# A change to a kernel

A Trainium2 kernel in Tile. Each change is traced through the code before it is run; then its result is given, and at the end why.

## The inputs

From the reference program:

~~~python
kernel_name = 'mk_prb_d1_jaxref_r4_c800f6'
_drawn_inputs = setup_inputs
def setup_inputs(seed: int=0):
    np.random.seed(seed)
    _w = jnp.asarray
    def _L0_attn_setup():
        import jax, jax.numpy as jnp
        import numpy as np
        B, S, D = (2, 512, 256)
        N_HEADS, N_KV_HEADS = (16, 4)
        HEAD_DIM = D // N_HEADS
        KV_GROUPS = N_HEADS // N_KV_HEADS
        ROPE_BASE = 10000.0
        def _apply_rope(t, cos, sin):
            t1, t2 = jnp.split(t, 2, axis=-1)
            return jnp.concatenate([t1 * cos - t2 * sin, t1 * sin + t2 * cos], axis=-1)
        key = jax.random.key(seed)
        ks = jax.random.split(key, 5)
        s = 0.02
        return {'x': jax.random.normal(ks[0], (B, S, D), dtype=jnp.float32), 'wq': jax.random.normal(ks[1], (D, D), dtype=jnp.float32) * s, 'wk': jax.random.normal(ks[2], (D, N_KV_HEADS * HEAD_DIM), dtype=jnp.float32) * s, 'wv': jax.random.normal(ks[3], (D, N_KV_HEADS * HEAD_DIM), dtype=jnp.float32) * s, 'wo': jax.random.normal(ks[4], (D, D), dtype=jnp.float32) * s}
    _L0_attn_in = _L0_attn_setup()
    def _L0_ffn_setup():
        import jax, jax.numpy as jnp
        import numpy as np
        B, N, D = (4, 512, 256)
        SPARSITY = 0.01
        key = jax.random.key(seed)
        k1, k2, k3 = jax.random.split(key, 3)
        x = jax.random.normal(k1, (B, N, D), dtype=jnp.float32)
        spatial = jax.random.normal(k2, (D, D), dtype=jnp.float32) * 0.02
        freq = jnp.fft.fft(spatial, axis=-1)
        k = int(D * SPARSITY)
        mag = jnp.abs(freq)
        kth = jax.lax.top_k(mag, k)[0][:, -1:]
        w_sparse = jnp.where(mag >= kth, freq, 0.0 + 0j)
        bias = jax.random.normal(k3, (D,), dtype=jnp.float32) * 0.01
        return {'x': x, 'w_freq_real': jnp.real(w_sparse).astype(jnp.float32), 'w_freq_imag': jnp.imag(w_sparse).astype(jnp.float32), 'bias': bias}
    _L0_ffn_in = _L0_ffn_setup()
    _d = {'L0_attn_x': _L0_attn_in['x'], 'L0_attn_wq': _L0_attn_in['wq'], 'L0_attn_wk': _L0_attn_in['wk'], 'L0_attn_wv': _L0_attn_in['wv'], 'L0_attn_wo': _L0_attn_in['wo'], 'L0_ffn_w_freq_real': _L0_ffn_in['w_freq_real'], 'L0_ffn_w_freq_imag': _L0_ffn_in['w_freq_imag'], 'L0_ffn_bias': _L0_ffn_in['bias']}
    _x0 = _d['L0_attn_x']
    _d['L0_attn_x'] = jax.random.normal(jax.random.fold_in(jax.random.key(seed), 1), (2, 2048, 256), dtype=_x0.dtype)
    del _x0
    return _d
def setup_inputs(seed=0):
    import zlib
    import numpy as np
    out = dict(_drawn_inputs(seed))
    spreads = {}
    factors = {'L0_attn_wq': 8.0,
     'L0_attn_wk': 8.0,
     'L0_attn_wv': 8.0,
     'L0_attn_wo': 8.0,
     'L0_ffn_bias': 27.383}
    for name, (base, spread) in spreads.items():
        noise = np.random.default_rng([zlib.crc32(name.encode()), seed]).standard_normal(out[name].shape)
        drawn = base * np.exp(spread * noise) if base else spread * noise
        out[name] = jnp.asarray(drawn.astype(out[name].dtype))
    for name, factor in factors.items():
        out[name] = (out[name] * factor).astype(out[name].dtype)
    return out
~~~

## The kernel

This version passes the check below.

~~~python
from contextlib import ExitStack
import numpy as np
import concourse.bass as bass
import concourse.tile as tile
from concourse import mybir
from concourse.masks import make_identity
from concourse._compat import with_exitstack
F32 = mybir.dt.float32
BF16 = mybir.dt.bfloat16
AF = mybir.ActivationFunctionType
ALU = mybir.AluOpType
AX = mybir.AxisListType
PSUM = bass.MemoryType.PSUM
P = 128
EPS = 1e-5
NEG = -1e30
@with_exitstack
def tile_attn_plus_spectral_ffn(
    ctx: ExitStack,
    tc: tile.TileContext,
    x: bass.AP,
    wq: bass.AP,
    wk: bass.AP,
    wv: bass.AP,
    wo: bass.AP,
    w_re: bass.AP,
    w_im: bass.AP,
    bias: bass.AP,
    rope: bass.AP,
    dft: bass.AP,
    out: bass.AP,
):
    nc = tc.nc
    _, S, D = x.shape
    B = x.shape[0]
    DH = 16
    HALF = DH // 2
    NKV = wk.shape[1] // DH
    NH = D // DH
    NG = NH // NKV
    KVD = NKV * DH
    QD = 32
    SB = 512
    NI = SB // P
    NJ = S // SB
    NK = D // P
    SCALE = DH ** -0.5
    NC = NK + 1
    HP = P // 2
    QPART = "hhmhmlm"
    KPART = "hmhlmhl"
    KC = DH * len(QPART)
    KA = KC + 3
    blocks = [(b, j) for j in range(NJ) for b in range(B)]
    NB = len(blocks)
    at_block = {bj: n for n, bj in enumerate(blocks)}
    const = ctx.enter_context(tc.tile_pool(name="const", bufs=1))
    work = ctx.enter_context(tc.tile_pool(name="work", bufs=1))
    ps_st = ctx.enter_context(tc.tile_pool(name="ps_st", bufs=3, space=PSUM))
    ps_s = ctx.enter_context(tc.tile_pool(name="ps_s", bufs=2, space=PSUM))
    ps_av = ctx.enter_context(tc.tile_pool(name="ps_av", bufs=1, space=PSUM))
    def pair_bank(name, dt=F32):
        return ps_s.tile([P, 2, SB * 4 // mybir.dt.size(dt)], dt, tag="s", name=name)
    order = ctx.enter_context(tc.manual_schedule())
    def block_rows(n):
        b, j = blocks[n]
        return x[b, j * SB : (j + 1) * SB, :].rearrange("(i p) d -> p i d", p=P)
    xt = {}
    def load_x(n):
        xt[n] = work.tile([P, NI, D], F32, tag="xt", bufs=2, name=f"xt{n}")
        nc.sync.dma_start(out=xt[n], in_=block_rows(n))
    load_x(0)
    wk_sb = const.tile([P, NK, KVD], F32, name="wk_sb")
    nc.scalar.dma_start(out=wk_sb, in_=wk.rearrange("(c p) n -> p c n", p=P))
    wq_sb = const.tile([P, NK, D], F32, name="wq_sb")
    nc.scalar.dma_start(out=wq_sb, in_=wq.rearrange("(c p) n -> p c n", p=P))
    trig = const.tile([P, S // P, 3, HALF], F32, name="trig")
    nc.sync.dma_start(out=trig, in_=rope.rearrange("p (t k d) -> p t k d", k=3, d=HALF))
    wv_sb = const.tile([P, NK, KVD], F32, name="wv_sb")
    nc.scalar.dma_start(out=wv_sb, in_=wv.rearrange("(c p) n -> p c n", p=P))
    load_x(1)
    ident = const.tile([P, P], F32, name="ident")
    make_identity(nc, ident)
    neg_half = const.tile([P, NI], F32, name="neg_half")
    nc.gpsimd.memset(neg_half, -0.5)
    spec = {}
    for name, src, tag, bufs in (
        ("wre", w_re, "att", 2), ("dc", dft[0], "att", 2),
        ("wim", w_im, "attT", 1), ("ds", dft[1], "avs", 2),
    ):
        spec[name] = work.tile([P, NK, D], F32, tag=tag, bufs=bufs, name=name)
        nc.gpsimd.dma_start(out=spec[name], in_=src.rearrange("(c p) n -> p c n", p=P))
    wo_sb = const.tile([P, NK, D], F32, name="wo_sb")
    nc.gpsimd.dma_start(out=wo_sb, in_=wo.rearrange("(c p) n -> p c n", p=P))
    bias_sb = const.tile([P, D], F32, name="bias_sb")
    nc.gpsimd.dma_start(out=bias_sb, in_=bias.partition_broadcast(P))
    ident_h = const.tile([P, P], BF16, name="ident_h")
    nc.vector.tensor_copy(ident_h, ident)
    masks = []
    for name, sign in (("mask", 1), ("mask_t", -1)):
        m = const.tile([P, P], BF16, tag=name, name=name)
        nc.gpsimd.memset(m, 0.0)
        nc.gpsimd.affine_select(
            out=m, in_=m, pattern=[[-sign, P]], compare_op=ALU.is_ge, fill=NEG, base=0,
            channel_multiplier=sign,
        )
        masks.append(m)
    mask, mask_t = masks
    rstd, shift = {}, {}
    def row_stats(n):
        mv = work.tile([P, NI, 2], F32, tag="mv", bufs=2, name=f"mv{n}")
        for i in range(NI):
            st = work.tile([P, 6], F32, tag="bn", bufs=3, name=f"bn{n}_{i}")
            nc.vector.bn_stats(st, xt[n][:, i, :])
            nc.vector.bn_aggr(mv[:, i, :], st)
        rstd[n] = work.tile([P, NI], F32, tag="rs", bufs=2, name=f"rs{n}")
        nc.gpsimd.tensor_scalar(rstd[n], mv[:, :, 1], EPS, None, ALU.add)
        nc.gpsimd.tensor_tensor(rstd[n], rstd[n], neg_half, ALU.pow)
        shift[n] = work.tile([P, NI], F32, tag="sh", bufs=2, name=f"sh{n}")
        nc.vector.scalar_tensor_tensor(
            shift[n], mv[:, :, 0], -1.0, rstd[n], ALU.mult, ALU.mult
        )
    wp = const.tile([P, NK, NC, P], F32, name="wp")
    def order_weights():
        for f in range(2):
            cols = slice(f * HP, (f + 1) * HP)
            nc.scalar.copy(
                wp[:, :, NK, cols].rearrange("p k (e h) -> p k e h", h=NKV),
                wk_sb.rearrange("p k (h e) -> p k e h", h=NKV),
            )
        for f in range(2):
            cols = slice(f * HP, (f + 1) * HP)
            for k in range(NK):
                nc.scalar.copy(
                    wp[:, k, 0:NK, cols].rearrange("p c (e h) -> p c e h", h=NKV),
                    wq_sb[:, k, :].rearrange("p (c f h e) -> p f c e h", c=NK, f=2, h=NKV)[:, f],
                )
    cs = const.tile([P, NJ, 2, SB], F32, name="cs")
    def rotary_table(j):
        ex = []
        def expand():
            for a in range(2):
                ex.append(work.tile([P, NI, P], F32, tag="raw", bufs=3, name=f"trx{j}_{a}"))
            for f in range(2):
                for a, e, k in ((0, 0, 0), (0, 1, 0), (1, 0, 2), (1, 1, 1)):
                    at = f * HP + e * QD
                    nc.vector.tensor_copy(
                        ex[a][:, :, at : at + QD].rearrange("p i (d h) -> p i d h", h=NKV),
                        trig[:, j * NI : (j + 1) * NI, k, :]
                        .unsqueeze(3)
                        .to_broadcast([P, NI, HALF, NKV]),
                    )
        def turn():
            ps = pair_bank(f"ps_tr{j}")
            for i in range(NI):
                for a in range(2):
                    nc.tensor.transpose(ps[:, a, i * P : (i + 1) * P], ex[a][:, i, :], ident)
            nc.scalar.copy(cs[:, j, :, :], ps)
        return expand, turn
    mff = const.tile([P, NK, D], F32, name="mff")
    def spectral_matrix():
        wre, wim, dc, ds_ = (spec[k] for k in ("wre", "wim", "dc", "ds"))
        neg_s = work.tile([P, NK, D], F32, tag="xr", bufs=3, name="neg_s")
        at_ = work.tile([P, NK, D], F32, tag="xr", bufs=3, name="at_")
        et_ = work.tile([P, NK, D], F32, tag="xr", bufs=3, name="et_")
        nc.gpsimd.tensor_scalar(neg_s, ds_, -1.0, None, ALU.mult)
        pieces = []
        def left(o, dst, parts):
            cols = slice(o * P, (o + 1) * P)
            ps = pair_bank(f"ps_ff{o}")[:, 0, :D]
            for a, (w, f) in enumerate(parts):
                for c in range(NK):
                    nc.tensor.matmul(
                        ps, w[:, c, cols], f[:, c, :],
                        start=(a == 0 and c == 0), stop=(a == 1 and c == NK - 1),
                    )
            nc.scalar.mul(dst[:, o, :], ps, 1.0 / D)
        def right(r):
            cols = slice(r * P, (r + 1) * P)
            ps = pair_bank(f"ps_mff{r}")[:, 0, :D]
            for a, (w, f) in enumerate(((at_, dc), (et_, neg_s))):
                for c in range(NK):
                    nc.tensor.matmul(
                        ps, w[:, c, cols], f[:, c, :],
                        start=(a == 0 and c == 0), stop=(a == 1 and c == NK - 1),
                    )
            nc.scalar.copy(mff[:, r, :], ps)
        for o in range(NK):
            pieces.append(lambda o=o: left(o, at_, ((wre, dc), (wim, ds_))))
            pieces.append(lambda o=o: left(o, et_, ((wim, dc), (wre, neg_s))))
        for r in range(NK):
            pieces.append(lambda r=r: right(r))
        return pieces
    xnT, va, kst, qst = {}, {}, {}, {}
    def project(n):
        b, j = blocks[n]
        eng = nc.vector if n == 0 else nc.gpsimd
        raw, sw, part = {}, {}, {}
        def norm():
            for i in range(NI):
                eng.tensor_scalar(
                    xt[n][:, i, :], xt[n][:, i, :], rstd[n][:, i : i + 1], shift[n][:, i : i + 1],
                    ALU.mult, ALU.add,
                )
            va[n] = const.tile([P, NI, NKV, QD], F32, tag=f"va{n}", name=f"va{n}")
            nc.gpsimd.memset(va[n], 1.0)
            kst[n] = const.tile([P, NKV, SB], BF16, tag=f"kst{n}", name=f"kst{n}")
            nc.gpsimd.memset(kst[n][96:P, :, :], 1.0)
        def transpose_x():
            xnT[n] = work.tile([P, NK, SB], F32, tag="xnT", bufs=3, name=f"xnT{n}")
            ps = pair_bank(f"ps_x{n}")
            for c in range(NK):
                for i in range(NI):
                    nc.tensor.transpose(
                        ps[:, c, i * P : (i + 1) * P], xt[n][:, i, c * P : (c + 1) * P], ident
                    )
            if n == 0:
                nc.scalar.copy(xnT[n][:, 0, :], ps[:, 0, :])
                nc.vector.tensor_copy(xnT[n][:, 1, :], ps[:, 1, :])
            else:
                nc.scalar.copy(xnT[n], ps)
        def features(c):
            ps = pair_bank(f"ps_q{n}_{c}")[:, 0, :]
            for k in range(NK):
                nc.tensor.matmul(
                    ps, wp[:, k, c, :], xnT[n][:, k, :], start=(k == 0), stop=(k == NK - 1)
                )
            raw[c] = work.tile([P, SB], F32, tag="raw", bufs=3, name=f"raw{n}_{c}")
            nc.scalar.copy(raw[c], ps)
            sw[c] = work.tile([P, SB], F32, tag="sw", bufs=3, name=f"sw{n}_{c}")
            for at in range(0, P, HP):
                one, two = slice(at, at + QD), slice(at + QD, at + HP)
                nc.sync.dma_start(out=sw[c][one, :], in_=raw[c][two, :])
                nc.sync.dma_start(out=sw[c][two, :], in_=raw[c][one, :])
        def proj_v():
            ps = pair_bank(f"ps_v{n}")[:, 0, :]
            pv = ps[:, : NI * KVD].rearrange("p (i n) -> p i n", i=NI)
            for i in range(NI):
                for k in range(NK):
                    nc.tensor.matmul(
                        pv[:, i, :], xnT[n][:, k, i * P : (i + 1) * P], wv_sb[:, k, :],
                        start=(k == 0), stop=(k == NK - 1),
                    )
            nc.scalar.copy(va[n][:, :, :, 0:DH], pv.rearrange("p i (h d) -> p i h d", d=DH))
        def queue(f):
            if n == 0:
                return (nc.scalar, nc.gpsimd)[f] if f is not None else nc.sync
            return nc.sync
        def stack(c, a_part):
            src = part[c][:, "hml".index(a_part), :]
            for a in range(len(QPART)):
                rows = slice(a * DH, (a + 1) * DH)
                if c == NK:
                    if KPART[a] == a_part:
                        queue(None).dma_start(out=kst[n][rows, :, :], in_=src[0:HP, :])
                elif QPART[a] == a_part:
                    for f in range(2):
                        q = queue(f if c == 0 else None)
                        q.dma_start(
                            out=qst[n, 2 * c + f][rows, :, :], in_=src[f * HP : (f + 1) * HP, :]
                        )
        def rotate(c):
            ra = work.tile([P, SB], F32, tag="ra", bufs=1, name=f"ra{n}_{c}")
            eng.tensor_tensor(ra, raw[c], cs[:, j, 0, :], ALU.mult)
            eng.tensor_tensor(sw[c], sw[c], cs[:, j, 1, :], ALU.mult)
            eng.tensor_tensor(raw[c], ra, sw[c], ALU.add)
        def split(c):
            if c < NK:
                for g in (2 * c, 2 * c + 1):
                    qst[n, g] = work.tile([P, NKV, SB], BF16, tag="qst", bufs=8, name=f"qst{n}_{g}")
            part[c] = work.tile([P, 3, SB], BF16, tag="part", bufs=3, name=f"part{n}_{c}")
            ra = work.tile([P, SB], F32, tag="ra", bufs=1, name=f"rb{n}_{c}")
            eng.tensor_copy(part[c][:, 0, :], raw[c])
            stack(c, "h")
            eng.tensor_tensor(ra, raw[c], part[c][:, 0, :], ALU.subtract)
            eng.tensor_copy(part[c][:, 1, :], ra)
            stack(c, "m")
            eng.tensor_tensor(part[c][:, 2, :], ra, part[c][:, 1, :], ALU.subtract)
            stack(c, "l")
        return {
            "norm": norm, "x": transpose_x, "v": proj_v,
            **{f"proj{c}": (lambda c=c: features(c)) for c in range(NC)},
            **{f"rot{c}": (lambda c=c: rotate(c)) for c in range(NC)},
            **{f"split{c}": (lambda c=c: split(c)) for c in range(NC)},
        }
    units = [(n, g) for n in range(NB) for g in range(NG)]
    def maxima(n, g):
        b, j = blocks[n]
        t = {}
        slots = []
        def row_max(i, k, pr):
            if "mx" not in t:
                t["mx"] = work.tile([P, NI, NKV, NJ], F32, tag="mx", bufs=3, name=f"mx{n}_{g}")
            wd = SB if k < j else (i + 1) * P
            ps = pair_bank(f"sm{n}_{g}_{i}_{k}_{pr}")
            for e in range(2):
                h = 2 * pr + e
                nc.tensor.matmul(
                    ps[:, e, :wd],
                    qst[n, g][0:KC, h, i * P : (i + 1) * P],
                    kst[at_block[b, k]][0:KC, h, :wd],
                    start=True, stop=(k < j),
                )
                if k == j:
                    nc.tensor.matmul(
                        ps[:, e, wd - P : wd], ident_h, mask, start=False, stop=True
                    )
            nc.vector.tensor_reduce(
                t["mx"][:, i, 2 * pr : 2 * pr + 2, k], ps[:, :, :wd], AX.X, ALU.max
            )
        def parts():
            nm = work.tile([P, NI, NKV], F32, tag="nm", bufs=2, name=f"nm{n}_{g}")
            nc.vector.tensor_reduce(
                nm, t["mx"][:, :, :, : j + 1], AX.X, ALU.max, negate=True
            )
            t["np"] = work.tile([P, NI, 3, NKV], BF16, tag="np", bufs=2, name=f"np{n}_{g}")
            nc.vector.tensor_copy(t["np"][:, :, 0, :], nm)
            nc.vector.tensor_tensor(nm, nm, t["np"][:, :, 0, :], ALU.subtract)
            nc.vector.tensor_copy(t["np"][:, :, 1, :], nm)
            nc.vector.tensor_tensor(t["np"][:, :, 2, :], nm, t["np"][:, :, 1, :], ALU.subtract)
        def spread():
            ps = pair_bank(f"ps_m{n}_{g}", BF16)
            for i in range(NI):
                nc.tensor.transpose(
                    ps[0 : 3 * NKV, 0, i * P : (i + 1) * P],
                    t["np"][:, i, :, :].rearrange("p a h -> p (a h)"),
                    ident_h,
                )
            mt = work.tile([3 * NKV, SB], BF16, tag="mt", bufs=2, name=f"mt{n}_{g}")
            nc.scalar.copy(mt, ps[0 : 3 * NKV, 0, :SB])
            nc.scalar.dma_start(out=qst[n, g][KC:KA, :, :], in_=mt)
        for i in range(NI):
            for k in range(j + 1):
                for pr in range(NKV // 2):
                    slots.append(lambda i=i, k=k, pr=pr: row_max(i, k, pr))
        return slots, parts, spread
    es, av = {}, {}
    def scores(u, t, pr):
        n, g = units[u]
        b, j = blocks[n]
        kb = kst[at_block[b, t // NI]]
        kc = (t % NI) * P
        lo = max(0, t - j * NI) * P
        es[u, t, pr] = work.tile([P, 2, SB], F32, tag="es", bufs=6, name=f"es{u}_{t}_{pr}")
        for e in range(2):
            h = 2 * pr + e
            ps = ps_st.tile([P, SB], F32, tag="st", name=f"st{u}_{t}_{h}")
            nc.tensor.matmul(
                ps[:, lo:], kb[0:KA, h, kc : kc + P], qst[n, g][0:KA, h, lo:],
                start=True, stop=(t < j * NI),
            )
            if t >= j * NI:
                nc.tensor.matmul(ps[:, lo : lo + P], ident_h, mask_t, start=False, stop=True)
            nc.scalar.activation(es[u, t, pr][:, e, lo:], ps[:, lo:], AF.Exp, scale=SCALE)
    def values(u, t):
        n, g = units[u]
        b, j = blocks[n]
        nt = (j + 1) * NI
        if t == 0:
            av[u] = ps_av.tile([P, SB], F32, tag="av", name=f"av{u}")
        lo = max(0, t - j * NI) * P
        for h in range(NKV):
            nc.tensor.matmul(
                av[u][QD * h : QD * (h + 1), lo:],
                va[at_block[b, t // NI]][:, t % NI, h, :],
                es[u, t, h // 2][:, h % 2, lo:],
                start=(t == 0), stop=(t == nt - 1),
            )
    att, attT, avs = {}, {}, {}
    def take(u):
        avs[u] = work.tile([P, SB], F32, tag="avs", bufs=2, name=f"avs{u}")
        nc.scalar.copy(avs[u], av[u])
    def divide(u):
        n, g = units[u]
        if g == 0:
            att[n] = work.tile([P, NI, NG, NKV, DH], F32, tag="att", bufs=2, name=f"att{n}")
        ps = pair_bank(f"ps_a{u}")[:, 0, :].rearrange("p (i h e) -> p i h e", i=NI, h=NKV)
        for i in range(NI):
            nc.tensor.transpose(
                ps[:, i, :, :].rearrange("p h e -> p (h e)"), avs[u][:, i * P : (i + 1) * P], ident
            )
        rc = work.tile([P, NI, NKV], F32, tag="rc", bufs=2, name=f"rc{u}")
        nc.vector.reciprocal(rc, ps[:, :, :, DH])
        nc.vector.tensor_tensor(
            att[n][:, :, g], ps[:, :, :, 0:DH],
            rc.unsqueeze(3).to_broadcast([P, NI, NKV, DH]), ALU.mult,
        )
    def turn_back(n, c):
        if c == 0:
            attT[n] = work.tile([P, NK, SB], F32, tag="attT", bufs=1, name=f"attT{n}")
        ps = pair_bank(f"ps_t{n}_{c}")[:, 0, :]
        for i in range(NI):
            nc.tensor.transpose(
                ps[:, i * P : (i + 1) * P],
                att[n][:, i, 2 * c : 2 * c + 2].rearrange("p g h e -> p (g h e)"), ident,
            )
        nc.scalar.copy(attT[n][:, c, :], ps)
    xr = {}
    def residual(n, r):
        b, j = blocks[n]
        xr[n, r] = work.tile([P, 2, D], F32, tag="xr", bufs=3, name=f"xr{n}_{r}")
        at = j * SB + 2 * r * P
        nc.sync.dma_start(
            out=xr[n, r], in_=x[b, at : at + 2 * P, :].rearrange("(i p) d -> p i d", p=P)
        )
        nc.gpsimd.tensor_tensor(
            xr[n, r], xr[n, r], bias_sb.unsqueeze(1).to_broadcast([P, 2, D]), ALU.add
        )
    def output(n, i):
        b, j = blocks[n]
        r, e = divmod(i, 2)
        po = pair_bank(f"po{n}_{i}")[:, 0, :D]
        cols = slice(i * P, (i + 1) * P)
        pairs = [(xnT[n][:, c, cols], mff[:, c, :]) for c in range(NK)]
        pairs += [(attT[n][:, c, cols], wo_sb[:, c, :]) for c in range(NK)]
        for a, (lhs, rhs) in enumerate(pairs):
            nc.tensor.matmul(po, lhs, rhs, start=(a == 0), stop=(a == len(pairs) - 1))
        nc.vector.tensor_tensor(xr[n, r][:, e, :], po, xr[n, r][:, e, :], ALU.add)
        if e == 1:
            at = j * SB + 2 * r * P
            nc.sync.dma_start(
                out=out[b, at : at + 2 * P, :].rearrange("(i p) d -> p i d", p=P), in_=xr[n, r]
            )
    LEAD = 1.3
    LAG = 2
    steps = [(u, t) for u, (n, g) in enumerate(units) for t in range((blocks[n][1] + 1) * NI)]
    first = {}
    for at, (u, t) in enumerate(steps):
        first.setdefault(u, at)
    first[len(units)] = len(steps)
    todo = {}
    def when(at, what):
        todo.setdefault(at, []).append(what)
    def step_at(units_done):
        u = min(max(units_done, 0.0), float(len(units)))
        k = min(int(u), len(units) - 1)
        return first[k] + (u - k) * (first[k + 1] - first[k])
    made = [maxima(n, g) for n, g in units]
    a_list, a_upto = [], [0]
    for u, (slots, parts, spread) in enumerate(made):
        for k, s in enumerate(slots):
            a_list.append(s)
            if u and k == 1:
                a_list.append(made[u - 1][2])
        a_list.append(parts)
        a_upto.append(len(a_list))
    a_list.append(made[-1][2])
    a_upto[-1] = len(a_list)
    def a_target(units_done):
        u = min(units_done, float(len(units)))
        k = min(int(u), len(units) - 1)
        return int(a_upto[k] + (u - k) * (a_upto[k + 1] - a_upto[k]))
    p = [project(n) for n in range(NB)]
    def run(n, *names):
        for name in names:
            p[n][name]()
    done = 0
    def run_a(upto):
        nonlocal done
        while done < upto:
            a_list[done]()
            done += 1
    K, Q0, Q1 = NK, 0, 1
    row_stats(0)
    order_weights()
    run(0, "norm")
    expand, turn = rotary_table(0)
    expand()
    run(0, "x", f"proj{K}")
    turn()
    run(0, f"proj{Q0}")
    row_stats(1)
    run(1, "norm")
    run(0, f"rot{K}", f"split{K}", f"proj{Q1}", f"rot{Q0}", f"split{Q0}", "v")
    run(0, f"rot{Q1}", f"split{Q1}")
    load_x(2)
    fill = [p[1][name] for name in ("x", f"proj{K}", f"proj{Q0}", f"proj{Q1}", "v")]
    fill.append(lambda: run(1, *[f"{w}{c}" for c in (K, Q0, Q1) for w in ("rot", "split")]))
    fill += spectral_matrix()
    fill.pop(0)()
    fill.pop(0)()
    first_a = a_target(LEAD)
    for k in range(first_a):
        run_a(k + 1)
        if k % 2 and fill:
            fill.pop(0)()
    for what in fill:
        what()
    PLAN = (
        (16, "stats"), (15, "norm"), (12, "x"), (11, f"proj{K}"), (10, f"proj{Q0}"),
        (10, f"rot{K}"), (10, f"split{K}"), (9, f"proj{Q1}"), (8, "v"), (8, f"rot{Q0}"),
        (7, f"split{Q0}"), (5, f"rot{Q1}"), (4, f"split{Q1}"),
    )
    for n in range(2, NB):
        at = int(step_at(NG * n - LEAD - 0.2))
        p[n]["stats"] = lambda n=n: row_stats(n)
        if n > 2:
            when(max(0, at - 22), lambda n=n: load_x(n))
        if n % B == 0:
            expand, turn = rotary_table(n // B)
            when(at - 18, expand)
            when(at - 15, turn)
        for ahead, name in PLAN:
            when(at - ahead, p[n][name])
    for u, (n, g) in enumerate(units):
        end = first[u + 1]
        when(end + LAG - 1, lambda u=u: take(u))
        when(end + LAG, lambda u=u: divide(u))
        if g % 2:
            when(end + LAG + 2, lambda n=n, c=g // 2: turn_back(n, c))
        if g == NG - 1:
            for r in range(NI // 2):
                when(end + LAG - 4 + r, lambda n=n, r=r: residual(n, r))
            for i in range(NI):
                when(end + LAG + 3 + i, lambda n=n, i=i: output(n, i))
    last = max(max(todo), len(steps) + LAG)
    for at in range(last + 1):
        if at < len(steps):
            u, t = steps[at]
            frac = u + (t + 1) / (first[u + 1] - first[u])
            upto = a_target(frac + LEAD)
            scores(u, t, 0)
        if 0 <= at - LAG < len(steps):
            values(*steps[at - LAG])
        if at < len(steps):
            scores(u, t, 1)
            run_a(upto)
        for what in todo.get(at, []):
            what()
_INS = [
    "L0_attn_x", "L0_attn_wq", "L0_attn_wk", "L0_attn_wv", "L0_attn_wo",
    "L0_ffn_w_freq_real", "L0_ffn_w_freq_imag", "L0_ffn_bias",
]
def _rope_table(s, half):
    freq = np.float32(1.0) / np.float32(10000.0) ** (
        np.arange(half, dtype=np.float32) / np.float32(half)
    )
    ang = (np.arange(s, dtype=np.float32)[:, None] * freq[None, :]).astype(np.float64)
    t = np.stack([np.cos(ang), np.sin(ang), -np.sin(ang)], axis=1).astype(np.float32)
    return np.ascontiguousarray(t.reshape(s // P, P, 3 * half).transpose(1, 0, 2)).reshape(P, -1)
def _dft_table(d):
    k = np.outer(np.arange(d), np.arange(d)) % d
    ang = 2.0 * np.pi * k / d
    return np.stack([np.cos(ang), np.sin(ang)]).astype(np.float32)
def kernel(**inputs):
    import concourse.bacc as _bacc
    from concourse.bass_utils import run_bass_kernel_spmd as _run
    nc = _bacc.Bacc("TRN2", target_bir_lowering=False, num_devices=1)
    arrays, args = {}, []
    def give(name, a):
        a = np.ascontiguousarray(a)
        arrays[name] = a
        args.append(nc.dram_tensor(name, a.shape, mybir.dt.from_np(a.dtype), kind="ExternalInput").ap())
    for name in _INS:
        give(f"in_{name}_dram", inputs[name])
    b, s, d = inputs["L0_attn_x"].shape
    give("rope_dram", _rope_table(s, 8))
    give("dft_dram", _dft_table(d))
    args.append(nc.dram_tensor("out_0_dram", (b, s, d), F32, kind="ExternalOutput").ap())
    with tile.TileContext(nc) as tc:
        tile_attn_plus_spectral_ffn(tc, *args)
    r = _run(nc, [arrays], core_ids=[0])
    return r.results[0]["out_0_dram"]
~~~

## The check

Each version is built for the chip and then run in the instruction-level simulator with its race detector on. The run must end, and the outputs must be finite and agree with the reference within bounds. A version can fail by a data race, a semaphore race, a deadlock, NaN or inf, wrong values, a read of memory that it has not written, or a refusal by the build. The simulator fills memory that was never written with NaN and refuses most reads of bytes that still belong to an earlier tile. Tile gives a tile its slot at its first write; tiles of one tag take their slots in the order in which the code first writes them, while other ready work may be reordered; a deadlock over slots is found when the kernel is built.

## Change 1, to the kernel above

~~~diff
--- before.py
+++ after.py
@@ -59,8 +59,8 @@
     ps_st = ctx.enter_context(tc.tile_pool(name="ps_st", bufs=3, space=PSUM))
     ps_s = ctx.enter_context(tc.tile_pool(name="ps_s", bufs=2, space=PSUM))
     ps_av = ctx.enter_context(tc.tile_pool(name="ps_av", bufs=1, space=PSUM))
-    def pair_bank(name, dt=F32):
-        return ps_s.tile([P, 2, SB * 4 // mybir.dt.size(dt)], dt, tag="s", name=name)
+    def bank(name, dt=F32):
+        return ps_st.tile([P, SB * 4 // mybir.dt.size(dt)], dt, tag="st", name=name)
     order = ctx.enter_context(tc.manual_schedule())
     def block_rows(n):
         b, j = blocks[n]
@@ -96,16 +96,18 @@
     nc.gpsimd.dma_start(out=bias_sb, in_=bias.partition_broadcast(P))
     ident_h = const.tile([P, P], BF16, name="ident_h")
     nc.vector.tensor_copy(ident_h, ident)
-    masks = []
-    for name, sign in (("mask", 1), ("mask_t", -1)):
-        m = const.tile([P, P], BF16, tag=name, name=name)
-        nc.gpsimd.memset(m, 0.0)
-        nc.gpsimd.affine_select(
-            out=m, in_=m, pattern=[[-sign, P]], compare_op=ALU.is_ge, fill=NEG, base=0,
-            channel_multiplier=sign,
+    mask = const.tile([P, P], BF16, name="mask")
+    nc.gpsimd.memset(mask, 0.0)
+    nc.gpsimd.affine_select(
+        out=mask, in_=mask, pattern=[[-1, P]], compare_op=ALU.is_ge, fill=NEG, base=0,
+        channel_multiplier=1,
+    )
+    swap = const.tile([P, P], F32, name="swap")
+    for e in range(2):
+        nc.vector.tensor_copy(
+            swap.rearrange("p (a e q) -> p a e q", e=2, q=QD)[:, :, e, :],
+            ident.rearrange("p (a e q) -> p a e q", e=2, q=QD)[:, :, 1 - e, :],
         )
-        masks.append(m)
-    mask, mask_t = masks
     rstd, shift = {}, {}
     def row_stats(n):
         mv = work.tile([P, NI, 2], F32, tag="mv", bufs=2, name=f"mv{n}")
@@ -151,11 +153,11 @@
                         .to_broadcast([P, NI, HALF, NKV]),
                     )
         def turn():
-            ps = pair_bank(f"ps_tr{j}")
-            for i in range(NI):
-                for a in range(2):
-                    nc.tensor.transpose(ps[:, a, i * P : (i + 1) * P], ex[a][:, i, :], ident)
-            nc.scalar.copy(cs[:, j, :, :], ps)
+            for a in range(2):
+                ps = bank(f"ps_tr{j}_{a}")
+                for i in range(NI):
+                    nc.tensor.transpose(ps[:, i * P : (i + 1) * P], ex[a][:, i, :], ident)
+                nc.scalar.copy(cs[:, j, a, :], ps)
         return expand, turn
     mff = const.tile([P, NK, D], F32, name="mff")
     def spectral_matrix():
@@ -167,7 +169,7 @@
         pieces = []
         def left(o, dst, parts):
             cols = slice(o * P, (o + 1) * P)
-            ps = pair_bank(f"ps_ff{o}")[:, 0, :D]
+            ps = bank(f"ps_ff{o}")[:, :D]
             for a, (w, f) in enumerate(parts):
                 for c in range(NK):
                     nc.tensor.matmul(
@@ -177,7 +179,7 @@
             nc.scalar.mul(dst[:, o, :], ps, 1.0 / D)
         def right(r):
             cols = slice(r * P, (r + 1) * P)
-            ps = pair_bank(f"ps_mff{r}")[:, 0, :D]
+            ps = bank(f"ps_mff{r}")[:, :D]
             for a, (w, f) in enumerate(((at_, dc), (et_, neg_s))):
                 for c in range(NK):
                     nc.tensor.matmul(
@@ -195,45 +197,53 @@
     def project(n):
         b, j = blocks[n]
         eng = nc.vector if n == 0 else nc.gpsimd
-        raw, sw, part = {}, {}, {}
+        raw, sw, swp, part = {}, {}, {}, {}
+        def ones():
+            e = nc.vector if n < 2 else nc.gpsimd
+            va[n] = const.tile([P, NI, NKV, QD], F32, tag=f"va{n}", name=f"va{n}")
+            e.memset(va[n], 1.0)
+            kst[n] = const.tile([P, NKV, SB], BF16, tag=f"kst{n}", name=f"kst{n}")
+            for h in range(NKV):
+                e.memset(kst[n][96:P, h, :], 1.0)
         def norm():
             for i in range(NI):
                 eng.tensor_scalar(
                     xt[n][:, i, :], xt[n][:, i, :], rstd[n][:, i : i + 1], shift[n][:, i : i + 1],
                     ALU.mult, ALU.add,
                 )
-            va[n] = const.tile([P, NI, NKV, QD], F32, tag=f"va{n}", name=f"va{n}")
-            nc.gpsimd.memset(va[n], 1.0)
-            kst[n] = const.tile([P, NKV, SB], BF16, tag=f"kst{n}", name=f"kst{n}")
-            nc.gpsimd.memset(kst[n][96:P, :, :], 1.0)
         def transpose_x():
             xnT[n] = work.tile([P, NK, SB], F32, tag="xnT", bufs=3, name=f"xnT{n}")
-            ps = pair_bank(f"ps_x{n}")
             for c in range(NK):
+                ps = bank(f"ps_x{n}_{c}")
                 for i in range(NI):
                     nc.tensor.transpose(
-                        ps[:, c, i * P : (i + 1) * P], xt[n][:, i, c * P : (c + 1) * P], ident
-                    )
-            if n == 0:
-                nc.scalar.copy(xnT[n][:, 0, :], ps[:, 0, :])
-                nc.vector.tensor_copy(xnT[n][:, 1, :], ps[:, 1, :])
-            else:
-                nc.scalar.copy(xnT[n], ps)
+                        ps[:, i * P : (i + 1) * P], xt[n][:, i, c * P : (c + 1) * P], ident
+                    )
+                nc.scalar.copy(xnT[n][:, c, :], ps)
         def features(c):
-            ps = pair_bank(f"ps_q{n}_{c}")[:, 0, :]
+            ps = bank(f"ps_q{n}_{c}")
             for k in range(NK):
                 nc.tensor.matmul(
                     ps, wp[:, k, c, :], xnT[n][:, k, :], start=(k == 0), stop=(k == NK - 1)
                 )
             raw[c] = work.tile([P, SB], F32, tag="raw", bufs=3, name=f"raw{n}_{c}")
             nc.scalar.copy(raw[c], ps)
+        def other_half(c):
             sw[c] = work.tile([P, SB], F32, tag="sw", bufs=3, name=f"sw{n}_{c}")
+            if n < 2:
+                ps = bank(f"ps_sw{n}_{c}")
+                nc.tensor.matmul(ps, swap, raw[c], start=True, stop=True)
+                if n == 0:
+                    swp[c] = ps
+                else:
+                    nc.scalar.copy(sw[c], ps)
+                return
             for at in range(0, P, HP):
                 one, two = slice(at, at + QD), slice(at + QD, at + HP)
                 nc.sync.dma_start(out=sw[c][one, :], in_=raw[c][two, :])
                 nc.sync.dma_start(out=sw[c][two, :], in_=raw[c][one, :])
         def proj_v():
-            ps = pair_bank(f"ps_v{n}")[:, 0, :]
+            ps = bank(f"ps_v{n}")
             pv = ps[:, : NI * KVD].rearrange("p (i n) -> p i n", i=NI)
             for i in range(NI):
                 for k in range(NK):
@@ -242,9 +252,13 @@
                         start=(k == 0), stop=(k == NK - 1),
                     )
             nc.scalar.copy(va[n][:, :, :, 0:DH], pv.rearrange("p i (h d) -> p i h d", d=DH))
-        def queue(f):
-            if n == 0:
-                return (nc.scalar, nc.gpsimd)[f] if f is not None else nc.sync
+        turn = []
+        def queue(g):
+            if n == 0 and g == 1:
+                return nc.gpsimd
+            if n == 0 and g < 1:
+                turn.append(g)
+                return (nc.sync, nc.scalar)[len(turn) % 2]
             return nc.sync
         def stack(c, a_part):
             src = part[c][:, "hml".index(a_part), :]
@@ -252,17 +266,15 @@
                 rows = slice(a * DH, (a + 1) * DH)
                 if c == NK:
                     if KPART[a] == a_part:
-                        queue(None).dma_start(out=kst[n][rows, :, :], in_=src[0:HP, :])
+                        queue(-1).dma_start(out=kst[n][rows, :, :], in_=src[0:HP, :])
                 elif QPART[a] == a_part:
-                    for f in range(2):
-                        q = queue(f if c == 0 else None)
-                        q.dma_start(
-                            out=qst[n, 2 * c + f][rows, :, :], in_=src[f * HP : (f + 1) * HP, :]
-                        )
+                    for g in (2 * c, 2 * c + 1):
+                        at = g % 2 * HP
+                        queue(g).dma_start(out=qst[n, g][rows, :, :], in_=src[at : at + HP, :])
         def rotate(c):
             ra = work.tile([P, SB], F32, tag="ra", bufs=1, name=f"ra{n}_{c}")
             eng.tensor_tensor(ra, raw[c], cs[:, j, 0, :], ALU.mult)
-            eng.tensor_tensor(sw[c], sw[c], cs[:, j, 1, :], ALU.mult)
+            eng.tensor_tensor(sw[c], swp.get(c, sw[c]), cs[:, j, 1, :], ALU.mult)
             eng.tensor_tensor(raw[c], ra, sw[c], ALU.add)
         def split(c):
             if c < NK:
@@ -278,7 +290,8 @@
             eng.tensor_tensor(part[c][:, 2, :], ra, part[c][:, 1, :], ALU.subtract)
             stack(c, "l")
         return {
-            "norm": norm, "x": transpose_x, "v": proj_v,
+            "ones": ones, "norm": norm, "x": transpose_x, "v": proj_v,
+            **{f"swap{c}": (lambda c=c: other_half(c)) for c in range(NC)},
             **{f"proj{c}": (lambda c=c: features(c)) for c in range(NC)},
             **{f"rot{c}": (lambda c=c: rotate(c)) for c in range(NC)},
             **{f"split{c}": (lambda c=c: split(c)) for c in range(NC)},
@@ -287,27 +300,36 @@
     def maxima(n, g):
         b, j = blocks[n]
         t = {}
-        slots = []
+        slots, slots_done = [], []
         def row_max(i, k, pr):
-            if "mx" not in t:
-                t["mx"] = work.tile([P, NI, NKV, NJ], F32, tag="mx", bufs=3, name=f"mx{n}_{g}")
             wd = SB if k < j else (i + 1) * P
-            ps = pair_bank(f"sm{n}_{g}_{i}_{k}_{pr}")
-            for e in range(2):
+            ps = []
+            def head(e):
+                if e == 0:
+                    if not slots_done:
+                        t["mx"] = work.tile(
+                            [P, NI, NKV, NJ], F32, tag="mx", bufs=3, name=f"mx{n}_{g}"
+                        )
+                    slots_done.append(1)
+                    ps.append(
+                        ps_s.tile([P, 2, SB], F32, tag="s", name=f"sm{n}_{g}_{i}_{k}_{pr}")
+                    )
                 h = 2 * pr + e
                 nc.tensor.matmul(
-                    ps[:, e, :wd],
+                    ps[0][:, e, :wd],
                     qst[n, g][0:KC, h, i * P : (i + 1) * P],
                     kst[at_block[b, k]][0:KC, h, :wd],
                     start=True, stop=(k < j),
                 )
                 if k == j:
                     nc.tensor.matmul(
-                        ps[:, e, wd - P : wd], ident_h, mask, start=False, stop=True
-                    )
-            nc.vector.tensor_reduce(
-                t["mx"][:, i, 2 * pr : 2 * pr + 2, k], ps[:, :, :wd], AX.X, ALU.max
-            )
+                        ps[0][:, e, wd - P : wd], ident_h, mask, start=False, stop=True
+                    )
+                if e == 1:
+                    nc.vector.tensor_reduce(
+                        t["mx"][:, i, 2 * pr : 2 * pr + 2, k], ps[0][:, :, :wd], AX.X, ALU.max
+                    )
+            return [lambda: head(0), lambda: head(1)]
         def parts():
             nm = work.tile([P, NI, NKV], F32, tag="nm", bufs=2, name=f"nm{n}_{g}")
             nc.vector.tensor_reduce(
@@ -319,39 +341,42 @@
             nc.vector.tensor_copy(t["np"][:, :, 1, :], nm)
             nc.vector.tensor_tensor(t["np"][:, :, 2, :], nm, t["np"][:, :, 1, :], ALU.subtract)
         def spread():
-            ps = pair_bank(f"ps_m{n}_{g}", BF16)
+            ps = bank(f"ps_m{n}_{g}", BF16)
             for i in range(NI):
                 nc.tensor.transpose(
-                    ps[0 : 3 * NKV, 0, i * P : (i + 1) * P],
+                    ps[0 : 3 * NKV, i * P : (i + 1) * P],
                     t["np"][:, i, :, :].rearrange("p a h -> p (a h)"),
                     ident_h,
                 )
             mt = work.tile([3 * NKV, SB], BF16, tag="mt", bufs=2, name=f"mt{n}_{g}")
-            nc.scalar.copy(mt, ps[0 : 3 * NKV, 0, :SB])
+            nc.scalar.copy(mt, ps[0 : 3 * NKV, :SB])
             nc.scalar.dma_start(out=qst[n, g][KC:KA, :, :], in_=mt)
         for i in range(NI):
             for k in range(j + 1):
                 for pr in range(NKV // 2):
-                    slots.append(lambda i=i, k=k, pr=pr: row_max(i, k, pr))
+                    slots.append(row_max(i, k, pr))
         return slots, parts, spread
     es, av = {}, {}
-    def scores(u, t, pr):
+    def scores(u, t, h):
         n, g = units[u]
         b, j = blocks[n]
         kb = kst[at_block[b, t // NI]]
         kc = (t % NI) * P
         lo = max(0, t - j * NI) * P
-        es[u, t, pr] = work.tile([P, 2, SB], F32, tag="es", bufs=6, name=f"es{u}_{t}_{pr}")
-        for e in range(2):
-            h = 2 * pr + e
-            ps = ps_st.tile([P, SB], F32, tag="st", name=f"st{u}_{t}_{h}")
-            nc.tensor.matmul(
-                ps[:, lo:], kb[0:KA, h, kc : kc + P], qst[n, g][0:KA, h, lo:],
-                start=True, stop=(t < j * NI),
+        pr, e = divmod(h, 2)
+        if e == 0:
+            es[u, t, pr] = work.tile([P, 2, SB], F32, tag="es", bufs=6, name=f"es{u}_{t}_{pr}")
+        ps = ps_st.tile([P, SB], F32, tag="st", name=f"st{u}_{t}_{h}")
+        nc.tensor.matmul(
+            ps[:, lo:], kb[0:KA, h, kc : kc + P], qst[n, g][0:KA, h, lo:], start=True, stop=True
+        )
+        nc.scalar.activation(es[u, t, pr][:, e, lo:], ps[:, lo:], AF.Exp, scale=SCALE)
+        if e == 1 and t >= j * NI:
+            nc.gpsimd.affine_select(
+                out=es[u, t, pr][:, :, lo : lo + P], in_=es[u, t, pr][:, :, lo : lo + P],
+                pattern=[[0, 2], [1, P]], compare_op=ALU.is_ge, fill=0.0, base=0,
+                channel_multiplier=-1,
             )
-            if t >= j * NI:
-                nc.tensor.matmul(ps[:, lo : lo + P], ident_h, mask_t, start=False, stop=True)
-            nc.scalar.activation(es[u, t, pr][:, e, lo:], ps[:, lo:], AF.Exp, scale=SCALE)
     def values(u, t):
         n, g = units[u]
         b, j = blocks[n]
@@ -374,7 +399,7 @@
         n, g = units[u]
         if g == 0:
             att[n] = work.tile([P, NI, NG, NKV, DH], F32, tag="att", bufs=2, name=f"att{n}")
-        ps = pair_bank(f"ps_a{u}")[:, 0, :].rearrange("p (i h e) -> p i h e", i=NI, h=NKV)
+        ps = bank(f"ps_a{u}").rearrange("p (i h e) -> p i h e", i=NI, h=NKV)
         for i in range(NI):
             nc.tensor.transpose(
                 ps[:, i, :, :].rearrange("p h e -> p (h e)"), avs[u][:, i * P : (i + 1) * P], ident
@@ -388,7 +413,7 @@
     def turn_back(n, c):
         if c == 0:
             attT[n] = work.tile([P, NK, SB], F32, tag="attT", bufs=1, name=f"attT{n}")
-        ps = pair_bank(f"ps_t{n}_{c}")[:, 0, :]
+        ps = bank(f"ps_t{n}_{c}")
         for i in range(NI):
             nc.tensor.transpose(
                 ps[:, i * P : (i + 1) * P],
@@ -406,23 +431,25 @@
         nc.gpsimd.tensor_tensor(
             xr[n, r], xr[n, r], bias_sb.unsqueeze(1).to_broadcast([P, 2, D]), ALU.add
         )
-    def output(n, i):
+    def output(n, i, terms):
         b, j = blocks[n]
         r, e = divmod(i, 2)
-        po = pair_bank(f"po{n}_{i}")[:, 0, :D]
+        po = bank(f"po{n}_{i}_{terms[0]}")[:, :D]
         cols = slice(i * P, (i + 1) * P)
         pairs = [(xnT[n][:, c, cols], mff[:, c, :]) for c in range(NK)]
-        pairs += [(attT[n][:, c, cols], wo_sb[:, c, :]) for c in range(NK)]
-        for a, (lhs, rhs) in enumerate(pairs):
-            nc.tensor.matmul(po, lhs, rhs, start=(a == 0), stop=(a == len(pairs) - 1))
+        if NK in terms or NK + 1 in terms:
+            pairs += [(attT[n][:, c, cols], wo_sb[:, c, :]) for c in range(NK)]
+        for a in terms:
+            nc.tensor.matmul(po, *pairs[a], start=(a == terms[0]), stop=(a == terms[-1]))
         nc.vector.tensor_tensor(xr[n, r][:, e, :], po, xr[n, r][:, e, :], ALU.add)
-        if e == 1:
+        if terms[-1] == 2 * NK - 1 and (e == 1 or n == NB - 1):
             at = j * SB + 2 * r * P
-            nc.sync.dma_start(
-                out=out[b, at : at + 2 * P, :].rearrange("(i p) d -> p i d", p=P), in_=xr[n, r]
-            )
-    LEAD = 1.3
+            to = out[b, at : at + 2 * P, :].rearrange("(i p) d -> p i d", p=P)
+            one = slice(e, 2) if n == NB - 1 else slice(0, 2)
+            nc.sync.dma_start(out=to[:, one, :], in_=xr[n, r][:, one, :])
     LAG = 2
+    AHEAD = (3, 5, 5, 5)
+    RATE = 2.2
     steps = [(u, t) for u, (n, g) in enumerate(units) for t in range((blocks[n][1] + 1) * NI)]
     first = {}
     for at, (u, t) in enumerate(steps):
@@ -430,37 +457,54 @@
     first[len(units)] = len(steps)
     todo = {}
     def when(at, what):
-        todo.setdefault(at, []).append(what)
-    def step_at(units_done):
-        u = min(max(units_done, 0.0), float(len(units)))
-        k = min(int(u), len(units) - 1)
-        return first[k] + (u - k) * (first[k + 1] - first[k])
+        todo.setdefault(max(0, at), []).append(what)
     made = [maxima(n, g) for n, g in units]
-    a_list, a_upto = [], [0]
+    a_list, a_from = [], []
     for u, (slots, parts, spread) in enumerate(made):
-        for k, s in enumerate(slots):
-            a_list.append(s)
-            if u and k == 1:
-                a_list.append(made[u - 1][2])
-        a_list.append(parts)
-        a_upto.append(len(a_list))
-    a_list.append(made[-1][2])
-    a_upto[-1] = len(a_list)
-    def a_target(units_done):
-        u = min(units_done, float(len(units)))
-        k = min(int(u), len(units) - 1)
-        return int(a_upto[k] + (u - k) * (a_upto[k + 1] - a_upto[k]))
+        a_from.append(len(a_list))
+        for k, (one, two) in enumerate(slots):
+            then = []
+            if u and k == 2:
+                then.append(made[u - 1][2])
+            if k == len(slots) - 1:
+                then.append(parts)
+                if u == len(units) - 1:
+                    then.append(spread)
+            a_list.append((one, two, then))
+    a_from.append(len(a_list))
+    due = [0.0] * (len(steps) + 1)
+    for u in range(len(units)):
+        at = max(0, first[u] - AHEAD[blocks[units[u][0]][1]])
+        due[at] = max(due[at], a_from[u + 1])
+    due[0] = max(due[0], a_from[1] + 6)
+    due[len(steps)] = len(a_list)
+    for at in range(len(steps) - 1, -1, -1):
+        due[at] = max(due[at], due[at + 1] - RATE)
+    for at in range(len(steps)):
+        due[at + 1] = max(due[at], due[at + 1])
+    due = [int(d) for d in due]
+    done = 0
+    half = False
+    def a_half():
+        nonlocal done, half
+        one, two, then = a_list[done]
+        if half:
+            two()
+            done += 1
+            for what in then:
+                what()
+        else:
+            one()
+        half = not half
+    def run_a(upto):
+        while done < upto:
+            a_half()
     p = [project(n) for n in range(NB)]
     def run(n, *names):
         for name in names:
             p[n][name]()
-    done = 0
-    def run_a(upto):
-        nonlocal done
-        while done < upto:
-            a_list[done]()
-            done += 1
     K, Q0, Q1 = NK, 0, 1
+    run(0, "ones")
     row_stats(0)
     order_weights()
     run(0, "norm")
@@ -468,38 +512,37 @@
     expand()
     run(0, "x", f"proj{K}")
     turn()
-    run(0, f"proj{Q0}")
+    run(0, f"swap{K}", f"proj{Q0}")
     row_stats(1)
-    run(1, "norm")
-    run(0, f"rot{K}", f"split{K}", f"proj{Q1}", f"rot{Q0}", f"split{Q0}", "v")
+    run(0, f"rot{K}", f"swap{Q0}", f"split{K}")
+    run(1, "ones", "norm")
+    run(0, f"proj{Q1}", f"rot{Q0}", f"split{Q0}", f"swap{Q1}", "v")
+    run(1, "x", f"proj{K}", f"swap{K}")
     run(0, f"rot{Q1}", f"split{Q1}")
     load_x(2)
-    fill = [p[1][name] for name in ("x", f"proj{K}", f"proj{Q0}", f"proj{Q1}", "v")]
-    fill.append(lambda: run(1, *[f"{w}{c}" for c in (K, Q0, Q1) for w in ("rot", "split")]))
-    fill += spectral_matrix()
-    fill.pop(0)()
-    fill.pop(0)()
-    first_a = a_target(LEAD)
-    for k in range(first_a):
-        run_a(k + 1)
-        if k % 2 and fill:
-            fill.pop(0)()
-    for what in fill:
-        what()
+    run(1, f"rot{K}", f"split{K}", f"proj{Q0}", f"swap{Q0}", f"rot{Q0}", f"split{Q0}")
+    run_a(a_from[1])
+    run(1, f"proj{Q1}", "v", f"swap{Q1}")
+    run_a(due[0])
+    when(2, p[1][f"rot{Q1}"])
+    when(4, p[1][f"split{Q1}"])
+    for k, piece in enumerate(spectral_matrix()):
+        when(2 * k + 1, piece)
     PLAN = (
-        (16, "stats"), (15, "norm"), (12, "x"), (11, f"proj{K}"), (10, f"proj{Q0}"),
-        (10, f"rot{K}"), (10, f"split{K}"), (9, f"proj{Q1}"), (8, "v"), (8, f"rot{Q0}"),
-        (7, f"split{Q0}"), (5, f"rot{Q1}"), (4, f"split{Q1}"),
+        (18, "stats"), (17, "norm"), (17, "ones"), (14, "x"), (13, f"proj{K}"), (13, f"swap{K}"),
+        (12, f"proj{Q0}"), (12, f"swap{Q0}"), (11, f"proj{Q1}"), (11, f"swap{Q1}"), (10, "v"),
+        (11, f"rot{K}"), (11, f"split{K}"), (9, f"rot{Q0}"), (8, f"split{Q0}"), (6, f"rot{Q1}"),
+        (5, f"split{Q1}"),
     )
     for n in range(2, NB):
-        at = int(step_at(NG * n - LEAD - 0.2))
+        at = next(k for k, d in enumerate(due) if d >= a_from[NG * n])
         p[n]["stats"] = lambda n=n: row_stats(n)
         if n > 2:
-            when(max(0, at - 22), lambda n=n: load_x(n))
+            when(at - 24, lambda n=n: load_x(n))
         if n % B == 0:
             expand, turn = rotary_table(n // B)
-            when(at - 18, expand)
-            when(at - 15, turn)
+            when(at - 20, expand)
+            when(at - 17, turn)
         for ahead, name in PLAN:
             when(at - ahead, p[n][name])
     for u, (n, g) in enumerate(units):
@@ -510,21 +553,28 @@
             when(end + LAG + 2, lambda n=n, c=g // 2: turn_back(n, c))
         if g == NG - 1:
             for r in range(NI // 2):
-                when(end + LAG - 4 + r, lambda n=n, r=r: residual(n, r))
+                when(end - (12 if n == NB - 1 else 4) + r, lambda n=n, r=r: residual(n, r))
+            whole = tuple(range(2 * NK))
             for i in range(NI):
-                when(end + LAG + 3 + i, lambda n=n, i=i: output(n, i))
+                if n < NB - 1:
+                    when(end + LAG + 3 + i, lambda n=n, i=i: output(n, i, whole))
+                else:
+                    when(end - 8 + i, lambda n=n, i=i: output(n, i, whole[:-1]))
+                    when(end + LAG + 3, lambda n=n, i=i: output(n, i, whole[-1:]))
     last = max(max(todo), len(steps) + LAG)
     for at in range(last + 1):
         if at < len(steps):
-            u, t = steps[at]
-            frac = u + (t + 1) / (first[u + 1] - first[u])
-            upto = a_target(frac + LEAD)
-            scores(u, t, 0)
-        if 0 <= at - LAG < len(steps):
+            upto = due[at + 1]
+            extra = upto - done
+            for h in range(NKV):
+                scores(*steps[at], h)
+                if extra > h // 2:
+                    a_half()
+                if h == 1 and at >= LAG:
+                    values(*steps[at - LAG])
+            run_a(upto)
+        elif at - LAG < len(steps):
             values(*steps[at - LAG])
-        if at < len(steps):
-            scores(u, t, 1)
-            run_a(upto)
         for what in todo.get(at, []):
             what()
 _INS = [
~~~

### Trace

1. Hunks in order.
- `pair_bank` becomes `bank`, one 2 KiB tile of tag "st" (3 bufs). Tag "s" now serves only the row maxima.
- `mask_t` goes; `swap` [P,P] F32 arrives.
- `left`, `right`, `features`, `proj_v`, `spread`, `divide` and `turn_back` use one bank each, `turn` and `transpose_x` two.
- `ones` takes over the va/kst memsets.
- `other_half` makes `sw` by matmul for n<2; for n=0 the PSUM tile stays in `swp`.
- `queue` alternates engines.
- `row_max` splits into two heads.
- `scores` goes per head and masks after exp on gpsimd.
- `output` takes `terms` and stores differently for the last block.
- `due`, `a_half`, the prologue, `PLAN` and the main loop are rewritten; the spectral pieces go to steps 1, 3, ..., 11.

2. PSUM and SBUF space. ps_st has 3 banks, ps_s 2x2, ps_av 1, which is 8 of 8. The BF16 bank is [P,1024] at 2 bytes, 2 KiB. SBUF gains 512 B and loses 256 B. The listed tiles come to about 207,400 B against about 212,800, over 5 KiB of room.

3. Is `swap` the right permutation? Column (a,e,q) takes ident column (a,1-e,q). `matmul(ps, swap, raw[c])` gives swap.T @ raw, so output partition 0 receives raw partition 32 and 32 receives 0, the same map as the DMA pair `one`/`two`. `ident` is written before the copy. For n=0, `swp.get(c, sw[c])` is a PSUM operand of `eng` = nc.vector, with `cs` in SBUF. The Trainium skill's PSUM page permits one PSUM tensor input for VectorE. For n=1 gpsimd reads the SBUF copy, since swp is empty.

4. Does the held `swp[1]` starve tag "st"? After `swap{Q1}` of block 0 come ps_v0, ps_x1_0, ps_x1_1, ps_q1_2 and ps_sw1_2, and only then `rot{Q1}`. One slot stays held, and the other two turn over through scalar copies that do not depend on that rotation. The rotation itself needs only raw, cs and swp, all earlier. Tag "sw" is first written in the order 0_2, 0_0, 1_2, 0_1; the fourth takes the slot of 0_2, finished by `rot{K}`. No cycle.

5. The `due` numbers. Units have 8, 16, 24, 32 slots and 4, 8, 12, 16 steps. Unit 8 has first=32, so due[27]=80. Going back at 2.2, due[20]=64.6, due[12]=47, due[7]=36, due[0]=20.6, so int 20. `run_a(due[0])` reaches into unit 2, whose qst rows `split{Q1}` of block 0 wrote earlier. Unit 6 begins at entry 48, reached in step 12, and its qst comes from `split{Q1}` of block 1 at step 4. Written in time.

6. Does every spread precede its scores? Spread of u sits in entry a_from[u+1]+2. For j=0 due[first[u]] is at least a_from[u+1]+8-2.2, which is +5.8; the other j give +9.4, +8.6 and +7.8, all above 3. Unit 0's is entry 10 against 20. The last unit carries its own `spread`, and all its entries are due five steps early. Rows KC:KA are filled before they are read.

7. `a_half` pairing. extra=1 fires at h=0,1; extra=2 fires four halves; 3 leaves one entry to `run_a`. `half` ends False each step, so no tile is left between heads. Each `row_max` call owns its `ps` list and `head`, so the closures bind correctly.

8. Block 2: at=20. ones 3, x 6, proj{K} 7, rot{K} 9, split{Q0} 12, split{Q1} 15; unit 8 starts in step 20. qst has 8 slots: split{Q1} at step 15 needs qst0_2 and qst0_3, and unit 3 reads the latter through step 15's scores, issued before that step's todo. Raw: trx1 at step 0 uses two slots beside raw1_1, which goes at step 4. xnT3 at step 37 follows the last output of block 0 at step 24.

9. Slots lent to the spectral weights. wre and dc hold both "att" slots. `divide(0)` writes att[0] at step 4+2=6, but `left(1, et_)` reads wre at step 7 and dc lives to step 11. So a write waits for work later in the code. Is that a cycle? Take every engine in code order. VectorE stops at divide's multiply, holding one st bank. PE goes on to step 7: scores turn over the two remaining st banks through ScalarE. Entries 36 and 37 use two "s" tiles freed by the reductions of 34 and 35, which precede the divide on VectorE. Spread(3), in entry 34, was in step 6 before the divide. Then todo[7] begins with piece 3, registered before the PLAN items: its matmuls need one st bank and et_, already placed. wre is then released and att[0] gets its slot. The inversion has no cycle, though the margin is just those two "s" slots. How `manual_schedule` treats such a wait is not printed; other ready work may go ahead.

10. The other lent tags. wim ("attT") is last read at step 7, attT[0] is written at 12. ds is read by neg_s only. The three xr tiles end at step 11 and residual(0) starts at 12. mff is complete at 11, first used at 21.

11. Post-exp masking. `pattern=[[0, 2], [1, P]]`, multiplier -1: keep where query column minus key partition is at least 0, fill 0 elsewhere. That is the causal side for keys on partitions. It runs after both heads' exp and before `values`, two steps later. Can exp overflow on a masked key? q and k entries have a spread near 2.56, so scaled scores spread near 6.5; a gap of 88 is far beyond the tails.

12. Last block's output. Terms (0,1,2) at end-8+i read attT c=0, written at end-28. Term 3 starts a fresh group at end+5, after turn_back at end+4. The store has `one = slice(e, 2)`: e=0 stores both rows, with row 1 still partial, and e=1 stores row 1 again. Are the two writes of `out` ordered? Issue order on sync would not do it. However the first DMA reads `xr[n, r][:, 0:2, :]`, and the next add writes row 1 of it, so the add waits for that DMA's completion, which per the Trainium skill's DMA page means its data has landed. The second DMA waits for the add. The final value lands last.

13. Queues. In block 0, scalar and gpsimd DMA issues wait on VectorE splits; those depend only on earlier copies, and norm(1) precedes the g==1 issues on gpsimd. `take` at end+1 follows the last `values`; the next t=0 is at end+2.

14. Weighing. No certain fault was found. The riskiest new access is att[0]'s first write at step 6 while wre is read at step 7; it closes because `when(2 * k + 1, piece)` puts piece 3 at the head of todo[7], reachable by PE without VectorE. If the build insisted on strict code order for slots, a deadlock would come first. Second is the doubled row store, closed by the add into `xr`. A pass is expected.

Verdict before the run: it passes the check (chance of passing: 72 in 100).

### Result

The version deadlocked.

~~~text
DeadlockException: Deadlock detected!
Tile att0_936 (needed by I-944, InstTensorTensor from kernel.py::409) is waiting for a slot of tag 'att' of pool 'work' (bufs=2); all of that tag's slots are held by dc_93, wre_91.
Tile sm1_0_2_0_1_977 (needed by I-978, InstMatmult from kernel.py::318) is waiting for a slot of tag 's' of pool 'ps_s' (bufs=2); all of that tag's slots are held by sm1_0_1_0_1_949, sm1_0_2_0_0_967.
If the tiles on a line above must be live at the same time, raise bufs= for their tag or give some of them another tag.
  line 610, in kernel: with tile.TileContext(nc) as tc:
~~~

## Trying a fix

`att0`, first written by `divide(0)` at step 6, needs a slot held by `dc` and `wre`. Change 1 moved their readers into `when(2 * k + 1, piece)`: `wre` is last read by piece 3 at step 7, `dc` by piece 5 at step 11. Step 9 saw this inversion but miscounted. Twenty float subtractions of 2.2 from 80 evidently end just under 36, so `due[7]` is 35: entry 35 (`sm1_0_1_0_1`) comes after the divide, as its number 949 against 936 shows. VectorE stops at the divide, the reductions of 35 and 36 stay behind it, and entry 37 (`sm1_0_2_0_1`) stops PE before piece 3. The readers can be moved ahead of step 6's divide. Running one piece per step does that without more SBUF and does not lean on `due`.

~~~diff
--- before.py
+++ after.py
@@ -528,5 +528,5 @@
     when(4, p[1][f"split{Q1}"])
     for k, piece in enumerate(spectral_matrix()):
-        when(2 * k + 1, piece)
+        when(k + 1, piece)
     PLAN = (
         (18, "stats"), (17, "norm"), (17, "ones"), (14, "x"), (13, f"proj{K}"), (13, f"swap{K}"),
~~~

Pieces 0 to 5 now run at steps 1 to 6, and piece 5 is registered before `divide(0)` in `todo[6]`. Every reader of `wre` and `dc` thus precedes the first write of `att0`. `wim`, `ds` and the three "xr" tiles also end sooner, before `attT0`, `avs1` and `residual(0, 0)`. Each piece needs one "st" bank, freed by a ScalarE copy. The remaining risk is a second fault hidden by this one, such as the doubled row store. Chance of passing: 82 in 100.

The patched version passed the check.

The run confirms that the order of the pieces was the fault; the patched version was not run on a chip. The patch cures it: each lent tile is read before its slot's next first write. It gives up the wider spacing of the six pieces over steps 1 to 11, and keeps the rest of the change. The check passed with the doubled row store as it stands, which no run tested alone. No other place needs mending.

## Why change 1 failed

The rule: a tile that waits for a slot must not stand, on an in-order engine, ahead of anything that the slot's last reader needs. The original kernel ran all the pieces through `fill` before its main loop, so the readers of the lent tiles came ahead of any `divide`. `when(2 * k + 1, piece)` removed that protection and left only a margin in the row maxima, which `int(d)` then cut by one entry.

On a chip. The build stops while the instructions are being ordered, so no program exists and nothing reaches a chip.

The trace in hindsight. Step 9 saw the inversion but closed it on "entries 36 and 37 use two "s" tiles freed by the reductions of 34 and 35, which precede the divide on VectorE". That rested on step 5's exact "due[7]=36". The printed `due[at + 1] - RATE` and `int(d)` run in binary floating point. Near 80 one double step is 2^-46, and 2.2 is about 0.8 of a unit above a whole count of them, so each subtraction rounds to remove too much; the same happens below 64. The total falls a few 1e-14 short of 36. Step 7's own rule, that an extra of 3 leaves one entry to `run_a`, still puts entry 37 before the piece. Step 5's due[12]=47 is likewise 46, without effect on its conclusion.

Step 10's "ds is read by neg_s only" is false, though harmless here: `left(o, at_, ((wre, dc), (wim, ds_)))` reads it too, in the failing version last at step 5, and avs1, the first "avs" tile that can need its slot, is written at step 9.

Step 14 named the right access and then called it closed. The doubled row store that it ranked second is also in the patched version, which passed.

To carry over. When a tile borrows a tag's slot and its last read is moved later in the code than the next tile's first write, follow each in-order engine to that read and count the other tags' slots on the way. Compute any schedule index that passes through `int` of accumulated floats as the machine does, above all when the exact value is whole.
